# A change to a kernel

A Trainium2 kernel in raw Bass. Each change is traced through the code before it is run; then its result is given, and at the end why.

## The inputs

From the reference program:

~~~python
kernel_name = 'mk_recurrent_d4_jaxref_r8_c3e849'
~~~

The reference program's inputs, by name, type and shape:

~~~text
L0_attn_hidden_states: float32 [16, 256, 128]
L0_attn_alpha: float32 [1, 1, 128]
L0_attn_fc_w: float32 [128, 128]
L0_attn_fc_b: float32 [128]
L0_attn_fc_r_w: float32 [128, 128]
L0_attn_fc_r_b: float32 [128]
L0_attn_fc_i_w: float32 [128, 128]
L0_attn_fc_i_b: float32 [128]
L0_attn_fc_gate_w: float32 [128, 128]
L0_attn_fc_gate_b: float32 [128]
L0_attn_norm_w: float32 [128]
L0_attn_norm2_w: float32 [128]
L0_attn_mlp_gate_w: float32 [384, 128]
L0_attn_mlp_gate_b: float32 [384]
L0_attn_mlp_fc_w: float32 [384, 128]
L0_attn_mlp_fc_b: float32 [384]
L0_attn_out_w: float32 [128, 384]
L0_attn_out_b: float32 [128]
L0_ffn_wqkv: float32 [2, 128, 1536]
L0_ffn_q_scale: float32 [2, 64]
L0_ffn_k_scale: float32 [2, 64]
L0_ffn_wo: float32 [2, 512, 128]
L0_ffn_ln_g: float32 [2, 128]
L0_ffn_ln_b: float32 [2, 128]
L0_ffn_w1: float32 [2, 128, 682]
L0_ffn_b1: float32 [2, 682]
L0_ffn_w2: float32 [2, 341, 128]
L0_ffn_b2: float32 [2, 128]
L1_attn_w_attn: float32 [384, 128]
L1_attn_w_proj: float32 [128, 128]
L1_ffn_Wg: float32 [128, 8]
L1_ffn_bg: float32 [8]
L1_ffn_W1: float32 [8, 128, 512]
L1_ffn_b1: float32 [8, 512]
L1_ffn_W2: float32 [8, 512, 128]
L1_ffn_b2: float32 [8, 128]
L2_attn_Wqa: float32 [128, 64]
L2_attn_Wqb: float32 [64, 128]
L2_attn_Wkva: float32 [128, 32]
L2_attn_Wkvb: float32 [32, 64]
L2_attn_Wout: float32 [128, 128]
L2_attn_bout: float32 [128]
L2_ffn_W1: float32 [512, 128]
L2_ffn_b1: float32 [512]
L2_ffn_W2: float32 [128, 512]
L2_ffn_b2: float32 [128]
L3_attn_W_kv: float32 [128, 32]
L3_attn_g_kv: float32 [32]
L3_attn_W_kdec: float32 [32, 128]
L3_attn_W_vdec: float32 [32, 128]
L3_attn_W_q: float32 [128, 64]
L3_attn_W_qdec: float32 [64, 128]
L3_attn_W_krope: float32 [128, 512]
L3_attn_W_qrope: float32 [64, 512]
L3_attn_W_o: float32 [128, 128]
L3_ffn_w_freq_real: float32 [128, 128]
L3_ffn_w_freq_imag: float32 [128, 128]
L3_ffn_bias: float32 [128]
~~~

## The kernel

This version passes the check below. Parts that the changes do not touch are left out, as marked.

~~~python
from contextlib import ExitStack
import numpy as np
import concourse.bass as bass
from concourse import mybir
ALU = mybir.AluOpType
ACT = mybir.ActivationFunctionType
AX = mybir.AxisListType
F32 = mybir.dt.float32
BF16 = mybir.dt.bfloat16
I32, U32 = mybir.dt.int32, mybir.dt.uint32
P = 128
B, L = 16, 256
N = B * L
# ... lines 14 to 16 left out
H16, D8 = 16, 8
HP = H16 // 2
KEY_LAG, VALUE_LAG, VALUE_ROW, RING = 4, 6, 2, 4
# ... lines 20 to 23 left out
NEXP, EH = 8, 512
BIG = -1e30
CREDIT = 3
def const_cast():
    i = np.arange(P)
    ident = np.eye(P)
    causal = np.where(i[None, :] <= i[:, None], 0.0, BIG)
# ... lines 31 to 34 left out
    local_k0 = band(j, i[:, None])
    sel = np.zeros((P, H8 // 2, P))
# ... lines 37 to 45 stand in the diff
    return [("centre", np.eye(P) - 1.0 / P), ("mean", np.full((P, P), 1.0 / P)), ("block32", blk), ("identf", np.eye(P)),
            ("mean32", np.full((P, 32), 1.0 / 32)), ("ones", np.ones((P, P))),
# ... lines 48 to 57 left out
        both = -0.5 * np.concatenate([sign * a, a], 0).T
# ... lines 59 to 79 left out
def const_alibi():
# ... lines 81 to 86 left out
    hi = bf(v)
    mid = bf(v - hi)
    lo = v - hi - mid
    rows = np.stack([hi, mid, lo]).reshape(3, -1)
    ones = np.ones_like(rows)
    return np.concatenate([ones, -rows], 0), np.concatenate([rows, ones], 0)
def widths(parts):
    at, where = 0, {}
# ... lines 95 to 114 left out
W_MOEB = widths([("b1", NEXP * EH), ("b2", NEXP * P)])
# ... lines 116 to 120 left out
def pack(tile, where):
    def part(name, lo=0, n=None, rows=P):
        at, width = where[name]
# ... lines 124 to 128 left out
def at_least(eng, sem, value):
    if isinstance(value, int) and value <= 0:
        return
    eng.wait_ge(sem, value)
# ... lines 133 to 139 left out
def layer_norm(k, call, src, dst, shift=False, affine=None, gate=None, jobs=()):
    nc, s = k.nc, k.s
    base = call * NT
    cols = lambda t: slice(t * TILE, (t + 1) * TILE)
    places, bank, col = [], 6, 0
    for out, a, b in jobs:
        n = out.shape[-1]
        if col + n > TILE:
            bank, col = bank + 1, 0
# ... lines 149 to 151 left out
    with ExitStack() as ctx:
# ... lines 153 to 155 left out
        hs = ctx.enter_context(nc.sbuf_tensor(f"ln_hs{call}", [P, U, TILE], F32)) if shift else None
        block = ctx.enter_context(nc.Block())
        if shift or gate is not None:
            @block.gpsimd
            def _(pool):
                if shift:
                    rows = hs[64:128, :, :].rearrange("p u (b l) -> p (u b) l", l=L)
# ... lines 163 to 247 left out
def rms_norm(k, call, src, dst, weight, rows=P, mean="mean", before=None):
    nc, s = k.nc, k.s
    base = call * NT
    cols = lambda t: slice(t * TILE, (t + 1) * TILE)
# ... lines 252 to 260 left out
            def product(t):
                if before:
                    pe.wait_ge(s.rms_free, base + t + 1)
                    nc.tensor.matmul(k.ps[0:rows, t % U, :], before[0], before[1][:, cols(t)], start=True, stop=True
                                     ).then_inc(s.rms_product, 1)
# ... lines 266 to 301 left out
def feed_forward(k, call, units, src, chunks, gate_w, gate_b, value_w, value_b, out_w, out_b, resid, dst):
# ... lines 303 to 305 left out
    RH = 3 if value_w else 4
    with ExitStack() as ctx:
        gl = ctx.enter_context(nc.sbuf_tensor(f"ff_gl{call}", [P, RH, TILE], F32))
        hid = ctx.enter_context(nc.sbuf_tensor(f"ff_hid{call}", [P, RH, TILE], F32))
# ... lines 310 to 382 left out
def recurrent_mixer(k, w, work):
    nc, s = k.nc, k.s
    XN, S, Y = k.XN, k.S, k.Y
# ... lines 386 to 389 left out
    sp = outer.enter_context(nc.sbuf_tensor("mix_sp", [P, 6], F32))
# ... lines 391 to 486 left out
    first = 6
    last = first + (B - 1 - first) // slots * slots
# ... lines 489 to 495 left out
def done(i, lag):
    return min(max(i - lag + 1, 0), B) if isinstance(i, int) else i - lag + 1
def live(i, lag):
    return not isinstance(i, int) or 0 <= i - lag < B
LA_PAIRS = H8 // 2
LA_RING = 2
def local_attention(k, layer, w, rope, X0, Yd):
    nc, s, ps = k.nc, k.s, k.ps
    row0 = layer * B
    W65 = D64 + 1
    NS = 3
    HP8 = LA_PAIRS
    with ExitStack() as ctx:
# ... lines 509 to 523 left out
        nm = sb("nm", [P, 2, 2, HP8])
        nb = sb("nb", [P, 2, 2, HP8], BF16)
        m2 = sb("m2", [P, 2, P])
        mT = sb("mt", [P, NS, L], BF16)
        pr = sb("pr", [P, LA_RING, 2, 384])
        rec = sb("rec", [P, 2, 2])
        ot = sb("ot", [P, 2, HP8, P])
        oT = sb("oT", [P, HP8, L])
# ... lines 532 to 571 left out
            def product(i, n, p):
                if p == 0:
                    pe.wait_ge(s.la_shifted, 2 * (row0 + i + 1))
                at_least(pe, s.la_rot, 4 * (row0 + i) + p)
                t = p % 2
                nc.tensor.matmul(ps[:, 0, :], hs[:, n, t * P:(t + 1) * P], w("wq" if p < 2 else "wk"), start=True, stop=True
                                 ).then_inc(s.la_product, 1)
# ... lines 579 to 584 left out
                    m = nc.tensor.transpose(ps[:, 1, c * P:(c + 1) * P], qn[:, p % 2, c * P:(c + 1) * P], k.cf("identf"))
# ... lines 586 to 588 left out
            def scores(i, n, y):
                if y == 0:
                    pe.wait_ge(s.la_qk, 4 * (row0 + i + 1))
                at_least(pe, s.la_max, HP8 * (row0 + i) + y)
                for first, cols, lo, hi in ((0, 0, 0, P), (P, P, 64, L)):
                    for e in range(2):
                        q, kk = stack(n, 0, e, y), stack(n, 1, e, y)
                        nc.tensor.matmul(ps[:, 4 + e, cols:cols + hi - lo], q[:, first:first + P], kk[:, lo:hi],
                                         start=(cols == 0), stop=False, skip_group_check=True)
            def score_masks():
                for e in range(2):
                    nc.tensor.matmul(ps[:, 4 + e, 0:P], k.cb("ident"), k.cb("local_q0"), start=False, stop=False,
                                     skip_group_check=True)
                    m = nc.tensor.matmul(ps[:, 4 + e, P:P + 192], k.cb("ident"), k.cb("local_q1"), start=False, stop=True,
                                         skip_group_check=True)
                m.then_inc(s.la_score, 1)
            def keyed(i, n, y):
                if y == 0:
                    pe.wait_ge(s.la_mt, row0 + i + 1)
                at_least(pe, s.la_prob, HP8 * (row0 + i) + y)
                for keys, cols, lo, hi in ((P, 0, P, L), (0, P, 0, 192)):
                    for e in range(2):
                        q, kk = stack(n, 0, e, y), stack(n, 1, e, y)
                        nc.tensor.matmul(ps[:, 6 + e, cols:cols + hi - lo], kk[:, keys:keys + P], q[:, lo:hi],
                                         start=(cols == 0), stop=False, skip_group_check=True)
                for cols, lo, hi in ((0, P, L), (P, 0, 192)):
                    for e in range(2):
                        r = slice(64 * e, 64 * e + 64)
                        nc.tensor.matmul(ps[:, 6 + e, cols:cols + hi - lo], k.cb("sel", y * P, P)[r, :], mT[r, n, lo:hi],
                                         start=False, stop=False, skip_group_check=True)
            def keyed_masks():
                for e in range(2):
                    nc.tensor.matmul(ps[:, 6 + e, 0:P], k.cb("ident"), k.cb("local_k0", 0, P), start=False, stop=False,
                                     skip_group_check=True)
                    m = nc.tensor.matmul(ps[:, 6 + e, P:P + 192], k.cb("ident"), k.cb("local_k0"), start=False, stop=True,
                                         skip_group_check=True)
                m.then_inc(s.la_keyed, 1)
# ... lines 626 to 641 left out
                nc.tensor.matmul(ps[:, 2, :], hs[:, n, t * P:(t + 1) * P], w("wv"), start=True, stop=True
                                 ).then_inc(s.la_vprod, 1)
            def turn(i, half):
                b = row0 + i - 4
                pe.wait_ge(s.la_divided, 4 * b + 2 * (half + 1))
                at_least(pe, s.la_vread, 2 * (row0 + done(i - 1, 2)) + (half + 1 if live(i, 2) else 0))
                at_least(pe, s.la_turned, 2 * b + half)
                pe.nop(nofuse=True)
                for c in range(2):
                    for q in range(2):
                        at = c * L + q * P
                        m = nc.tensor.transpose(ps[:, 2, at:at + P], ot[:, q, 2 * half + c, :], k.cf("identf"))
                m.then_inc(s.la_turn, 1)
# ... lines 655 to 659 left out
                    m = nc.tensor.matmul(ps[:, 1, 0:L], w("wo", c * P, P), oT[:, c, :], start=(c == 0), stop=(c == 3))
# ... lines 661 to 667 left out
                    m = nc.tensor.transpose(ps[:, 1, q * P:(q + 1) * P], m2[:, q, :], k.cf("identf"))
# ... lines 669 to 701 left out
        def _(act):
            act.wait_ge(s.la_init, 4 * (layer + 1))
            def step(i, n):
                b = row0 + i
                for x in range(4):
# ... lines 707 to 718 left out
                    if live(i, row1):
                        p = (x - 1) % 4
                        r, nr = b - row1, (n - row1) % NS
# ... lines 722 to 748 left out
        def _(dve):
# ... lines 750 to 773 left out
            def negated(r):
# ... lines 775 to 778 left out
                to = m2[:].rearrange("p q (e c) -> p q e c", e=2)
# ... lines 780 to 794 left out
            def rotate(i, p):
# ... lines 796 to 800 left out
                to = heads(tb[:, p % 2, :])
# ... lines 802 to 809 left out
            def step(i, n):
                b = row0 + i
                for x in range(4):
                    if live(i, 5) and x == 1:
                        dve.wait_ge(s.la_out, b - 4)
                        cols = bass.ds((i - 5) * L, L)
                        nc.vector.tensor_tensor(Yd[:, cols], ps[:, 1, 0:L], X0[:, cols], ALU.add).then_inc(s.la_stored, 1)
# ... lines 817 to 828 left out
def attention(k, call, scale, stack_rows, rounds, product_at, value_from, value_w, out_w, out_b, make):
    nc, s, ps = k.nc, k.s, k.ps
    slots = 3
    row0 = call * B
    rd0, sd0, md0 = k.rounds, k.stack_dmas, k.max_dmas
    with ExitStack() as ctx:
        sb = lambda n, shape, dt=F32: ctx.enter_context(nc.sbuf_tensor(f"at{call}_{n}", shape, dt))
        a = Core()
        a.row0, a.rd0, a.slots = row0, rd0, slots
        make(a, sb)
# ... lines 839 to 845 stand in the diff
        V = sb("v", [P, slots, 2, 8, 64])
        m2 = sb("m2", [P, slots, 2, P])
        mh = sb("mh", [H16, L], a.dtype)
        ml = sb("ml", [H16, L], a.dtype) if split else None
        pr = sb("pr", [P, RING, 2, 384])
        raw = sb("raw", [P, 2, L])
# ... lines 852 to 858 stand in the diff
        block = ctx.enter_context(nc.Block())
        @block.sync
        def _(sp):
# ... lines 862 to 868 stand in the diff
                    at_least(sp, s.at_mrow, 16 * (md0 + nm * (i - 3)))
                    sp.nop(nofuse=True)
                    for part, t in ((0, mh), (1, ml)):
                        if t is not None:
                            for e in range(2):
                                r = 64 * e + stack_rows + part
# ... lines 875 to 895 stand in the diff
            rows_pipeline(sp, step, 5, slots)
        @block.gpsimd
        def _(pool):
            nc.gpsimd.memset(m2[:], 0.0).then_inc(s.at_init, 1)
# ... lines 900 to 904 left out
            def step(i, n):
                for x in range(HP):
                    a.pool_round(pool, i, n, x)
                r, nr = i + 1 - VALUE_ROW, (n + 1 - VALUE_ROW) % slots
                if live(i, VALUE_ROW - 1):
                    if live(i, VALUE_ROW - 1 + slots):
                        at_least(pool, s.at_vprod, row0 + r - slots + 1)
                    nc.gpsimd.tensor_copy(xv[:, nr, :], value_from[1][0:value_from[0], bass.ds(r * L, L)]
                                          ).then_inc(s.at_fetched, 1)
# ... lines 914 to 958 stand in the diff
                        m = nc.tensor.transpose(ps[:, 0, (2 * q + half) * P:(2 * q + half + 1) * P],
# ... lines 960 to 1013 stand in the diff
                if x == 0:
                    at_least(pe, s.at_raw, row0 + i)
                    pe.wait_ge(s.at_vread, row0 + i + 1)
                half, slot = x // 4, x // 2 % 2
                for q, cols, first in ((0, 0, 0), (1, 2 * P, P)):
                    for e in range(2):
                        j = 2 * e + x % 2
                        o = ps[32 * j:32 * j + 32, 1, half * L + first:(half + 1) * L]
                        m = nc.tensor.matmul(o, V[:, n, q, 4 * half + j, 24 * slot:24 * slot + 32], pr[:, x % RING, e, cols:cols + L - first],
                                             start=(q == 0 and slot == 0), stop=(q == 1 and slot == 1),
                                             skip_group_check=True)
                m.then_inc(s.at_attended, 1)
# ... lines 1026 to 1049 stand in the diff
                        if live(i, row):
                            values(i - row, (n - row) % slots, (x - VALUE_LAG) % HP)
                            values(i - row, (n - row) % slots, (x + 1 - VALUE_LAG) % HP)
            rows_pipeline(pe, step, 5, slots)
        @block.scalar
        def _(act):
            a.act_init(act)
# ... lines 1057 to 1063 stand in the diff
                    row = 3 + (x < KEY_LAG)
# ... lines 1065 to 1085 stand in the diff
                        act.wait_ge(s.at_vprod, r + 1)
# ... lines 1087 to 1094 stand in the diff
            nc.vector.memset(a.Ks[:], 1.0).then_inc(s.at_zeroed, 1)
            def step(i, n):
                b = row0 + i
                for x in range(HP):
                    if live(i, 2):
                        r = (n - 2) % slots
                        if isinstance(i, int) and i == 2 and x == 0:
                            dve.wait_ge(s.at_init, 4 * call + 1)
# ... lines 1103 to 1127 stand in the diff
                        nc.vector.reciprocal(rec[:], each[:, :, 16:18]).then_inc(s.at_rec, 1)
                        dve.wait_ge(s.at_rec, b - 3)
                        wide = [P, 16, 2, D8]
                        nc.vector.tensor_tensor(ot[:].rearrange("p q (g s d) -> p (q g) s d", s=2, d=D8),
                                                each[:, :, 0:16].rearrange("p g (s d) -> p g s d", d=D8),
                                                rec[:].unsqueeze(3).to_broadcast(wide), ALU.mult).then_inc(s.at_divided, 1)
# ... lines 1134 to 1136 left out
def split_stacks(k, a, sb, name):
    nc, s = k.nc, k.s
    a.dtype = BF16
    a.parts = sb("parts", [P, 3, 2 * L], BF16)
    a.res = sb("res", [P, 2 * L])
# ... lines 1142 to 1153 stand in the diff
    a.scratch_stores, a.stack_loads = scratch_stores, stack_loads
    a.wait_parts = lambda sp, i: sp.wait_ge(s.at_parts, a.row0 + i + 1)
    def leading(act, i, src):
        at_least(act, s.at_scratch, 32 * (a.row0 + i))
        nc.scalar.copy(a.parts[:, 0, :], src).then_inc(s.at_hi, 1)
# ... lines 1159 to 1162 left out
    def middle(act, i):
        act.wait_ge(s.at_res, a.row0 + i + 1)
        nc.scalar.copy(a.parts[:, 1, :], a.res[:]).then_inc(s.at_mid, 1)
    def last(pool, i):
        pool.wait_ge(s.at_mid, a.row0 + i + 1)
        nc.gpsimd.tensor_tensor(a.parts[:, 2, :], a.res[:], a.parts[:, 1, :], ALU.subtract).then_inc(s.at_parts, 1)
    a.leading, a.rest, a.middle, a.last = leading, rest, middle, last
def alibi_attention(k, w, alibi):
    nc, s, ps = k.nc, k.s, k.ps
    def make(a, sb):
# ... lines 1173 to 1175 left out
        parts = [(j, c, slice(32 * j + 64 * c, 32 * j + 64 * c + 6)) for j in range(2) for c in range(2)]
# ... lines 1177 to 1184 left out
        def fill(sp):
            sp.wait_ge(s.alibi_cast, 1)
            for j, c, r in parts:
                sp.dma_start((a.Qs, a.Ks)[j][64 * c + 48:64 * c + 54, :, :],
                             rows16[r, :].unsqueeze(1).to_broadcast([6, a.slots, half])).then_inc(s.alibi_loaded, 16)
            sp.wait_ge(s.alibi_loaded, 128)
        a.fill_constant_rows = fill
        def cast(act):
            act.wait_ge(s.alibi_loaded, 64)
            nc.scalar.copy(rows16[:], k.Y[:, 0:half]).then_inc(s.alibi_cast, 1)
        a.act_init = cast
        def product(i, r):
            nc.tensor.matmul(ps[:, 0, 0:L], w("wq"), k.XN[:, bass.ds(i * L, L)], start=True, stop=True)
# ... lines 1198 to 1216 stand in the diff
        split_stacks(k, a, sb, "rope8")
        ta, tb, tq = sb("ta", [P, 2, L]), sb("tb", [P, 2, L]), sb("tq", [P, 2, L])
        a.load_constant_rows = a.fill_constant_rows = a.act_init = nothing
        def product(i, r):
            nc.tensor.matmul(ps[:, 0, 0:L], fold[:, 2 * r, :], k.XN[:, bass.ds(i * L, L)], start=True, stop=True)
            return nc.tensor.matmul(ps[:, 0, L:2 * L], fold[:, 2 * r + 1, :], k.XN[:, bass.ds(i * L, L)], start=True, stop=True)
        a.product = product
        def vector_round(dve, i, n, x):
            if x in (3, 4):
                r = x - 3
                dve.wait_ge(s.at_product, a.rd0 + 2 * i + r + 1)
                at_least(dve, s.at_sum, 2 * i + r - 1)
                nc.vector.tensor_tensor(ta[:, r, :], ps[:, 0, 0:L], w("cos"), ALU.mult)
                nc.vector.tensor_tensor(tb[:, r, :], ps[:, 0, L:2 * L], w("sin"), ALU.mult).then_inc(s.at_used, 1)
# ... lines 1231 to 1233 left out
        def pool_round(pool, i, n, x):
            if live(i, 0) and x in (4, 5):
                r = x - 4
                pool.wait_ge(s.at_used, a.rd0 + 2 * i + r + 1)
                at_least(pool, s.at_res, a.row0 + i)
                nc.gpsimd.tensor_tensor(tq[:, r, :], ta[:, r, :], tb[:, r, :], ALU.add).then_inc(s.at_sum, 1)
# ... lines 1240 to 1242 left out
        def act_round(act, i, n, x):
            if x == 5:
                act.wait_ge(s.at_sum, 2 * i + 2)
                a.leading(act, i, tq[:].rearrange("p a t -> p (a t)"))
# ... lines 1247 to 1256 stand in the diff
        qk = sb("parts", [P, 2, 5, L])
# ... lines 1258 to 1266 stand in the diff
        def wait_parts(sp, i):
            sp.wait_ge(s.at_content, i + 1)
            sp.nop(nofuse=True)
            sp.wait_ge(s.at_sum, 2 * B + 4 * (i + 1))
        a.wait_parts = wait_parts
        def product(i, r):
            x = k.XN[:, bass.ds(i * L, L)]
            o = ps[:, 4 + r % 2, :]
            if r == 0:
                nc.tensor.matmul(o[:, 0:L], fold[:, 0:P], x, start=True, stop=True)
                return nc.tensor.matmul(o[:, L:2 * L], w("kd", rows=32), kvn[0:32, bass.ds(i * L, L)], start=True, stop=True)
            c = (r - 1) % 2
            src = fold[:, P:5 * P] if r < 3 else w("kr")
            nc.tensor.matmul(o[:, 0:L], src[:, c * P:(c + 1) * P], x, start=True, stop=True)
            return nc.tensor.matmul(o[:, L:2 * L], src[:, (c + 2) * P:(c + 3) * P], x, start=True, stop=True)
        a.product = product
        def act_round(act, i, n, x):
            if x == 2:
                act.wait_ge(s.at_product, a.rd0 + 5 * i + 1)
                at_least(act, s.at_scratch, 32 * (a.row0 + i))
                nc.scalar.copy(qk[:, :, 0, :], ps[:, 4, :].rearrange("p (a t) -> p a t", a=2)).then_inc(s.at_content, 1)
        a.act_round = act_round
# ... lines 1289 to 1314 left out
def experts(k, wgate, weights, both):
    nc, s, ps = k.nc, k.s, k.ps
    NCH = N // P
    XT = NCH + NEXP - 1
    XN = k.XN
# ... lines 1320 to 1323 left out
    with ExitStack() as ctx:
        sb = lambda n, shape, dt=F32: ctx.enter_context(nc.sbuf_tensor(f"moe_{n}", shape, dt))
        bias = sb("bias", [P, W_MOEB[1]])
# ... lines 1327 to 1331 left out
        scores = sb("scores", [NEXP, N])
# ... lines 1333 to 1335 left out
        at = sb("at", [P, NCH, NEXP])
# ... lines 1337 to 1397 left out
                        m = nc.tensor.transpose(ps[:, 1 + t % 7, q * P:(q + 1) * P], XN[:, at_:at_ + P], k.cf("identf"))
# ... lines 1399 to 1403 left out
                nc.tensor.matmul(ps[:, 0, n:2 * n], k.cf("before"), flat, start=True, stop=True
                                 ).then_inc(s.moe_prefix, 1)
# ... lines 1406 to 1463 left out
        first = 4
# ... lines 1465 to 1525 left out
                        nc.tensor.transpose(ps[:, n, 0:P], xin[:, n, :], k.cf("identf")).then_inc(s.moe_turned, 1)
# ... lines 1527 to 1585 left out
                        m = nc.tensor.transpose(ps[:, t, q * P:(q + 1) * P], xs[:, 4 * t + q, :], k.cf("identf"))
# ... lines 1587 to 1593 left out
    nc, s, ps = k.nc, k.s, k.ps
# ... lines 1595 to 1599 left out
        hi = ctx.enter_context(nc.sbuf_tensor(f"tern_hi{call}", [P, n], F32))
# ... lines 1601 to 1624 left out
    nc, ps = k.nc, k.ps
    done = k.folds
# ... lines 1627 to 1642 left out
    nc, s, ps = k.nc, k.s, k.ps
    base = call * NT
    cols = lambda t: slice(t * TILE, (t + 1) * TILE)
# ... lines 1646 to 1668 left out
class Signals:
    def __init__(self, new):
# ... lines 1671 to 1746 left out
        self.la_turned = new("la_turned")
        self.la_out = new("la_out")
# ... lines 1749 to 1755 stand in the diff
        self.at_vprod = new("at_vprod")
        self.at_fetched = new("at_fetched")
        self.at_used = new("at_used")
        self.at_product = new("at_product")
        self.at_vread = new("at_vread")
        self.at_max = new("at_max")
        self.at_score = new("at_score")
        self.at_shift = new("at_shift")
        self.at_mh = new("at_mh")
        self.at_mt = new("at_mt")
        self.at_mrow = new("at_mrow")
        self.at_prob = new("at_prob")
        self.at_divided = new("at_divided")
        self.at_attended = new("at_attended")
        self.at_raw = new("at_raw")
        self.at_turn = new("at_turn")
        self.at_back = new("at_back")
        self.at_turned = new("at_turned")
        self.at_zeroed = new("at_zeroed")
        self.at_stored = new("at_stored")
        self.at_out = new("at_out")
# ... lines 1777 to 1814 left out
        self.fold = new("fold")
# ... lines 1816 to 1821 left out
def program(nc, x, cast, conf, rope0, alibi_q, alibi_k, l0a, l0f0, l0f1, l1, moe, moeb, l2, l3, out):
    with ExitStack() as ctx:
# ... lines 1824 to 1827 left out
        k.X, k.XN, k.S, k.Y = (sb(n, [P, N]) for n in ("x", "xn", "s", "y"))
# ... lines 1829 to 1831 left out
        k.cb, k.cf = pack(castt, CAST[0]), pack(conft, CONF[0])
        k.ps = ctx.enter_context(nc.psum_tensor("ps", [P, 8, TILE], F32))
        k.shifts = k.rounds = k.stack_dmas = k.max_dmas = k.folds = 0
        raw = k.Y[:, 0:CAST[1]]
        stack = ExitStack()
        with stack:
            new = lambda n, shape, dt=F32: stack.enter_context(nc.sbuf_tensor(n, shape, dt))
            f0, f1, r0 = new("w_l0f0", [P, W_L0F[1]]), new("w_l0f1", [P, W_L0F[1]]), new("w_l0t", [P, W_L0T[1]])
            with nc.sbuf_tensor("w_l0a", [P, W_L0A[1]], F32) as a0:
# ... lines 1841 to 1943 left out
        at, n = where[0][name]
# ... lines 1945 to 1949 left out
def chunked(a, rows=P):
# ... lines 1951 to 1954 left out
    out, at = [], 0
# ... lines 1956 to 1982 left out
        wq, wk, wv = np.split(a["wqkv"][l], 3, 1)
# ... lines 1984 to 1991 left out
    wq, wk, wv = np.split(a["w_attn"], 3, 0)
# ... lines 1993 to 2019 left out
~~~

## The check

Each version is built for the chip and then run in the instruction-level simulator with its race detector on. The run must end, and the outputs must be finite and agree with the reference within bounds. A version can fail by a data race, a semaphore race, a deadlock, NaN or inf, wrong values, a read of memory that it has not written, or a refusal by the build. The simulator fills memory that was never written with NaN and refuses most reads of bytes that still belong to an earlier tile. The race detector takes semaphore waits and drains, with what follows from them, as order. Queue order serves between TensorE's matmuls and transposes, except in the row-tile case below; on another engine it does not order a compute instruction's write after an earlier compute instruction's read, whatever the distance. It also counts as data races, when nothing orders them, two engines on one PSUM bank and 32-partition quadrant, reads included; two matmuls from different row tiles of one tiling mode into one bank and quadrant; and two Pool instructions in which different Q7 cores both read or both write the same 16 partitions, the cores being counted from each operand's start partition. A wait on an engine's compute instruction covers its earlier compute instructions. Most reads of SBUF or PSUM bytes last written under another tensor's name are refused, padding included.

## Change 1, to the kernel above

~~~diff
--- before.py
+++ after.py
@@ -37,9 +37,10 @@
     for r in range(0, P, 32):
         for y in range(H8 // 2):
             sel[r + y, y] = 1.0
+    crossed = [(name + "_x", np.roll(a, P // 2, 0)) for name, a in (("causal_q", causal), ("causal_k", causal.T))]
     parts = [("ident", ident), ("causal_q", causal), ("causal_k", causal.T), ("local_q0", local_q0),
              ("local_q1", local_q1), ("local_k0", local_k0), ("sel", sel.reshape(P, -1))]
-    return parts
+    return parts + crossed
 def const_f32():
     c = np.arange(P)
     blk = (c[:, None] // 32 == c[None, :] // 32).astype(np.float64)
@@ -839,7 +840,18 @@
         split = a.dtype == BF16
         nm = 4 if split else 2
         last = stack_rows + nm // 2
-        deep = 2 if split else 1
+        deep = split
+        def score_bank(n, x):
+            return 2 + 2 * ((n + 2 * x) % 3) if deep else 2
+        def keyed_bank(n, x):
+            return 2 + 2 * ((n + 2 * x + 1) % 3) if deep else 6
+        def until(i, x, first, back):
+            u = HP * i + x - first - back + 1
+            return HP * row0 + (min(max(u, 0), HP * B) if isinstance(i, int) else u)
+        def scored_until(i, x, back):
+            return until(i, x, 2 * HP, back)
+        def keyed_until(i, x, back):
+            return until(i, x, 3 * HP + KEY_LAG, back)
         xv = sb("xv", [value_from[0], slots, L])
         a.Qs = sb("qs", [P, slots, HP * L], a.dtype)
         a.Ks = sb("ks", [P, slots, HP * L], a.dtype)
@@ -852,7 +864,7 @@
         rec = sb("rec", [P, 16, 2])
         ot = sb("ot", [P, 2, P])
         oT = sb("oT", [P, L])
-        nst = len(a.stack_loads(0))
+        nst = len(a.stack_loads(0, 0))
         k.rounds += rounds * B
         k.stack_dmas += nst * B
         k.max_dmas += nm * B
@@ -862,7 +874,22 @@
             a.load_constant_rows(sp)
             sp.wait_ge(s.at_zeroed, call + 1)
             a.fill_constant_rows(sp)
+            def load_half(i, n, g):
+                r, nr = i - 1, (n - 1) % slots
+                sem = (s.at_stacked0, s.at_stacked1)[g]
+                if g == 0:
+                    sp.wait_ge(s.at_scratch, 32 * (row0 + r + 1))
+                    sp.nop(nofuse=True)
+                at_least(sp, sem, 16 * (sd0 + nst * r))
+                sp.nop(nofuse=True)
+                if live(i, 1 + slots):
+                    at_least(sp, s.at_keyed, HP * (row0 + r - slots) + HP // 2 * (g + 1))
+                    sp.nop(nofuse=True)
+                for dst, src in a.stack_loads(nr, g):
+                    sp.dma_start(dst, src).then_inc(sem, 16)
             def step(i, n):
+                if live(i, 1):
+                    load_half(i, n, 0)
                 if live(i, 3):
                     sp.wait_ge(s.at_mt, row0 + i - 2)
                     sp.nop(nofuse=True)
@@ -875,21 +902,14 @@
                                 sp.dma_start(a.Qs[r:r + 1, n, :].rearrange("o (h t) -> o h t", t=L),
                                              t[8 * e:8 * e + 8, :]).then_inc(s.at_mrow, 16)
                 if live(i, 1):
-                    r, nr = i - 1, (n - 1) % slots
-                    sp.wait_ge(s.at_scratch, 32 * (row0 + r + 1))
-                    sp.nop(nofuse=True)
-                    at_least(sp, s.at_stacked, 16 * (sd0 + nst * r))
-                    sp.nop(nofuse=True)
-                    if live(i, 1 + slots):
-                        at_least(sp, s.at_keyed, HP * (row0 + r - slots + 1))
-                        sp.nop(nofuse=True)
-                    for dst, src in a.stack_loads(nr):
-                        sp.dma_start(dst, src).then_inc(s.at_stacked, 16)
+                    load_half(i, n, 1)
                 if live(i, 0):
                     a.wait_parts(sp, i)
                     sp.nop(nofuse=True)
                     if live(i, slots):
-                        at_least(sp, s.at_stacked, 16 * (sd0 + nst * (i - slots + 1)))
+                        at_least(sp, s.at_stacked0, 16 * (sd0 + nst * (i - slots + 1)))
+                        sp.nop(nofuse=True)
+                        at_least(sp, s.at_stacked1, 16 * (sd0 + nst * (i - slots + 1)))
                         sp.nop(nofuse=True)
                     for dst, src in a.scratch_stores(n):
                         sp.dma_start(dst, src).then_inc(s.at_scratch, 16)
@@ -914,45 +934,49 @@
             rows_pipeline(pool, step, 5, slots)
         @block.tensor
         def _(pe):
-            def earlier(i, x):
+            def bank_free(i, x):
                 if not isinstance(i, int):
                     return
+                at_least(pe, s.at_divided, row0 + done(i - (x <= 6), 4))
                 at_least(pe, s.at_turned, row0 + done(i - (x <= 0), 5))
-                at_least(pe, s.at_mt, row0 + done(i - (x <= 1), 3))
+                at_least(pe, s.at_mt, row0 + done(i - (x <= 0), 3))
                 at_least(pe, s.at_stored, row0 + done(i - (x <= 2), 5))
-                at_least(pe, s.at_vread, row0 + done(i - (x <= 5), VALUE_ROW))
-                if deep == 2:
+                at_least(pe, s.at_vread, row0 + done(i - (x <= 2), VALUE_ROW))
+                if deep:
                     at_least(pe, s.at_used, rd0 + rounds * done(i - (x <= 4), 0))
             def product(i, n, r):
-                if deep == 2 and r == 0:
-                    earlier(i, 3)
+                if deep and r == 0:
+                    bank_free(i, 3)
                     at_least(pe, s.at_stored, row0 + done(i, 5))
-                at_least(pe, s.at_used, rd0 + rounds * i + (r if deep == 2 else max(r - 1, 0)))
+                    at_least(pe, s.at_vread, row0 + done(i, VALUE_ROW))
+                at_least(pe, s.at_used, rd0 + rounds * i + (r if deep else max(r - 1, 0)))
                 a.product(i, r).then_inc(s.at_product, 1)
             def shifts(i, n):
-                earlier(i, 1)
+                bank_free(i, 0)
+                at_least(pe, s.at_divided, row0 + done(i - 1, 4))
                 pe.wait_ge(s.at_max, HP * (row0 + i - 2))
+                pe.nop(nofuse=True)
+                for q in range(2):
+                    m = nc.tensor.transpose(ps[:, 0, L + q * P:L + (q + 1) * P], m2[:, n, q, :], k.cf("identf"))
+                m.then_inc(s.at_shift, 1)
+            def value_rows(i, n):
+                bank_free(i, 2)
+                pe.wait_ge(s.at_fetched, row0 + done(i, VALUE_ROW))
+                at_least(pe, s.at_mt, row0 + done(i, 3))
                 at_least(pe, s.at_turned, row0 + done(i, 5))
                 pe.nop(nofuse=True)
                 for q in range(2):
-                    m = nc.tensor.transpose(ps[:, 0, q * P:(q + 1) * P], m2[:, n, q, :], k.cf("identf"))
-                m.then_inc(s.at_shift, 1)
-            def value_rows(i, n):
-                earlier(i, 5)
-                pe.wait_ge(s.at_fetched, row0 + done(i, VALUE_ROW))
-                if deep == 2:
+                    m = nc.tensor.matmul(ps[:, 0, L + q * P:L + (q + 1) * P], xv[:, n, q * P:(q + 1) * P], value_w,
+                                         start=True, stop=True)
+                m.then_inc(s.at_vprod, 1)
+            def turn(i):
+                bank_free(i, 6)
+                pe.wait_ge(s.at_raw, row0 + i - 3)
+                if deep:
                     at_least(pe, s.at_used, rd0 + rounds * done(i, 0))
                 else:
                     at_least(pe, s.at_stored, row0 + done(i, 5))
-                pe.nop(nofuse=True)
-                for q in range(2):
-                    m = nc.tensor.matmul(ps[:, 0, q * P:(q + 1) * P], xv[:, n, q * P:(q + 1) * P], value_w,
-                                         start=True, stop=True)
-                m.then_inc(s.at_vprod, 1)
-            def turn(i):
-                earlier(i, 7)
-                pe.wait_ge(s.at_raw, row0 + i - 3)
-                at_least(pe, s.at_vread, row0 + done(i, VALUE_ROW))
+                    at_least(pe, s.at_vread, row0 + done(i, VALUE_ROW))
                 pe.nop(nofuse=True)
                 for q in range(2):
                     for half in range(2):
@@ -960,54 +984,71 @@
                                                 raw[:, half, q * P:(q + 1) * P], k.cf("identf"))
                 m.then_inc(s.at_turn, 1)
             def turn_back(i):
-                earlier(i, 0)
+                bank_free(i, 0)
                 pe.wait_ge(s.at_divided, row0 + i - 4)
                 pe.nop(nofuse=True)
                 for q in range(2):
                     m = nc.tensor.transpose(ps[:, 0, q * P:(q + 1) * P], ot[:, q, :], k.cf("identf"))
                 m.then_inc(s.at_back, 1)
             def output(i):
-                earlier(i, 2)
+                bank_free(i, 2)
                 pe.wait_ge(s.at_turned, row0 + i - 4)
                 at_least(pe, s.at_mt, row0 + done(i, 3))
+                pe.nop(nofuse=True)
                 nc.tensor.matmul(ps[:, 0, 0:L], out_w, oT[:], start=True, stop=True).then_inc(s.at_out, 1)
             def stacks(n, x, e, rows):
                 r, c = slice(64 * e, 64 * e + rows), slice(x * L, (x + 1) * L)
                 return a.Qs[r, n, c], a.Ks[r, n, c]
+            def quarter_masks(bank, name):
+                for c in range(2):
+                    for e in range(2):
+                        r = slice(64 * e, 64 * e + 64)
+                        rows = k.cb(name if c == e else name + "_x")[r, :]
+                        out = ps[64 * c:64 * c + 64, bank + e, 0:3 * P].rearrange("p (b t) -> p b t", t=P)[:, 0:3:2, :]
+                        m = nc.tensor.matmul(out, k.cb("ident", 64 * e, 64)[r, :], rows.unsqueeze(1).to_broadcast([64, 2, P]),
+                                             start=False, stop=True, skip_group_check=True)
+                return m
             def scores(i, n, x):
-                u = HP * (row0 + i) + x
                 if x == 0:
-                    pe.wait_ge(s.at_stacked, 16 * (sd0 + nst * (i + 1)))
-                at_least(pe, s.at_max, u - deep + 1)
+                    pe.wait_ge(s.at_stacked0, 16 * (sd0 + nst * (i - 1)))
+                if x == HP // 2:
+                    pe.wait_ge(s.at_stacked1, 16 * (sd0 + nst * (i - 1)))
+                if deep:
+                    at_least(pe, s.at_prob, keyed_until(i, x, 2))
+                    if isinstance(i, int):
+                        at_least(pe, s.at_max, scored_until(i, x, 3))
+                else:
+                    at_least(pe, s.at_max, scored_until(i, x, 1))
+                pe.nop(nofuse=True)
+                bank = score_bank(n, x)
                 for block_q, cols, keys in ((0, 0, P), (P, P, 2 * P)):
-                    for e in range(2):
-                        q, kk = stacks(n, x, e, stack_rows)
-                        o = ps[:, 2 + 2 * (x % deep) + e, :]
-                        nc.tensor.matmul(o[:, cols:cols + keys], q[:, block_q:block_q + P], kk[:, 0:keys],
-                                         start=(cols == 0), stop=False, skip_group_check=True)
-            def masks(i, n, x):
-                for e in range(2):
-                    o = ps[:, 2 + 2 * (x % deep) + e, :]
-                    for cols in (0, 2 * P):
-                        m = nc.tensor.matmul(o[:, cols:cols + P], k.cb("ident"), k.cb("causal_q"), start=False,
-                                             stop=(cols > 0), skip_group_check=True)
-                m.then_inc(s.at_score, 1)
+                    for c in range(2):
+                        for e in range(2):
+                            q, kk = stacks((n - 2) % slots, x, e, stack_rows)
+                            nc.tensor.matmul(ps[64 * c:64 * c + 64, bank + e, cols:cols + keys],
+                                             q[:, block_q + 64 * c:block_q + 64 * c + 64], kk[:, 0:keys],
+                                             start=(cols == 0), stop=False, skip_group_check=True)
+                quarter_masks(bank, "causal_q").then_inc(s.at_score, 1)
             def keyed(i, n, x):
-                u = HP * (row0 + i) + x
-                if x == 0:
-                    pe.wait_ge(s.at_mrow, 16 * (md0 + nm * (i + 1)))
-                at_least(pe, s.at_prob, u)
+                row, p = 3 + (x < KEY_LAG), (x - KEY_LAG) % HP
+                if p == 0:
+                    pe.wait_ge(s.at_mrow, 16 * (md0 + nm * (i - row + 1)))
+                if deep:
+                    at_least(pe, s.at_max, scored_until(i, x, 1))
+                    if isinstance(i, int):
+                        at_least(pe, s.at_prob, keyed_until(i, x, 3))
+                else:
+                    at_least(pe, s.at_prob, keyed_until(i, x, 1))
+                pe.nop(nofuse=True)
+                bank = keyed_bank(n, x)
                 for keys, cols, first in ((0, 0, 0), (P, 2 * P, P)):
-                    for e in range(2):
-                        q, kk = stacks(n, x, e, last)
-                        nc.tensor.matmul(ps[:, 6 + e, cols:cols + L - first], kk[:, keys:keys + P], q[:, first:L],
-                                         start=(cols == 0), stop=False, skip_group_check=True)
-            def keyed_masks():
-                for e in range(2):
-                    for cols in (0, 2 * P):
-                        m = nc.tensor.matmul(ps[:, 6 + e, cols:cols + P], k.cb("ident"), k.cb("causal_k"), start=False,
-                                             stop=(cols > 0), skip_group_check=True)
-                m.then_inc(s.at_keyed, 1)
+                    for c in range(2):
+                        for e in range(2):
+                            q, kk = stacks((n - row) % slots, p, e, last)
+                            nc.tensor.matmul(ps[64 * c:64 * c + 64, bank + e, cols:cols + L - first],
+                                             kk[:, keys + 64 * c:keys + 64 * c + 64], q[:, first:L],
+                                             start=(cols == 0), stop=False, skip_group_check=True)
+                quarter_masks(bank, "causal_k").then_inc(s.at_keyed, 1)
             def values(i, n, x):
                 u = HP * (row0 + i) + x
                 pe.wait_ge(s.at_prob, u + 1)
@@ -1026,24 +1067,20 @@
             def step(i, n):
                 for x in range(HP):
                     if live(i, 2):
-                        scores(i - 2, (n - 2) % slots, x)
-                    row = 3 + (x < KEY_LAG)
-                    if live(i, row):
-                        keyed(i - row, (n - row) % slots, (x - KEY_LAG) % HP)
-                        keyed_masks()
-                    if live(i, 2):
-                        masks(i - 2, (n - 2) % slots, x)
+                        scores(i, n, x)
+                    if live(i, 3 + (x < KEY_LAG)):
+                        keyed(i, n, x)
                     if live(i, 5) and x == 0:
                         turn_back(i)
-                    if live(i, 3) and x == 1:
+                    if live(i, 3) and x == 0:
                         shifts(i, n)
                     if live(i, 5) and x == 2:
                         output(i)
-                    if live(i, 0) and x in product_at:
-                        product(i, n, product_at[x])
-                    if live(i, VALUE_ROW) and x == 5:
+                    if live(i, VALUE_ROW) and x == 2:
                         value_rows(i, (n - VALUE_ROW) % slots)
-                    if live(i, 4) and x == 7:
+                    for r in product_at.get(x, ()) if live(i, 0) else ():
+                        product(i, n, r)
+                    if live(i, 4) and x == 6:
                         turn(i)
                     if x % 2 == 0:
                         row = 3 + (x < VALUE_LAG)
@@ -1057,7 +1094,7 @@
             def step(i, n):
                 b = row0 + i
                 for x in range(HP):
-                    if live(i, 4) and x == (VALUE_LAG + 8) % HP:
+                    if live(i, 4) and x == 5:
                         act.wait_ge(s.at_attended, HP * (b - 3))
                         at_least(act, s.at_turn, b - 4)
                         nc.scalar.copy(raw[:].rearrange("p a t -> p (a t)"), ps[:, 1, :]).then_inc(s.at_raw, 1)
@@ -1065,21 +1102,16 @@
                     if live(i, row):
                         p = (x - KEY_LAG) % HP
                         u = HP * (b - row) + p
+                        at = keyed_bank(n, x)
                         act.wait_ge(s.at_keyed, u + 1)
                         at_least(act, s.at_attended, u - RING + 1)
-                        nc.scalar.activation(pr[:, p % RING, :, :], ps[:, 6:8, 0:384], ACT.Exp, scale=scale
+                        nc.scalar.activation(pr[:, p % RING, :, :], ps[:, at:at + 2, 0:384], ACT.Exp, scale=scale
                                              ).then_inc(s.at_prob, 1)
-                    if live(i, 0):
-                        a.act_round(act, i, n, x)
-                    if live(i, 5) and x == 0:
-                        act.wait_ge(s.at_back, b - 4)
-                        at_least(act, s.at_out, b - 5)
-                        nc.scalar.copy(oT[:], ps[:, 0, 0:L]).then_inc(s.at_turned, 1)
-                    if live(i, 3) and x == 1:
+                    if live(i, 3) and x == 0:
                         act.wait_ge(s.at_shift, b - 2)
                         at_least(act, s.at_mrow, 16 * (md0 + nm * (i - 3)))
-                        nc.scalar.copy(mh[:], ps[0:H16, 0, 0:L]).then_inc(s.at_mh if split else s.at_mt, 1)
-                    if live(i, VALUE_ROW) and x == 5:
+                        nc.scalar.copy(mh[:], ps[0:H16, 0, L:2 * L]).then_inc(s.at_mh if split else s.at_mt, 1)
+                    if live(i, VALUE_ROW) and x == 2:
                         r = b - VALUE_ROW
                         if isinstance(i, int) and i == VALUE_ROW:
                             act.wait_ge(s.at_init, 4 * (call + 1))
@@ -1087,8 +1119,18 @@
                         if live(i, VALUE_ROW + slots):
                             at_least(act, s.at_attended, HP * (r - slots + 1))
                         to = V[:, (n - VALUE_ROW) % slots, :, :, :].rearrange("p q i (s c) -> p (q i s) c", c=32)
-                        nc.scalar.copy(to[:, :, 0:D8], ps[:, 0, 0:L].rearrange("p (g d) -> p g d", d=D8)
+                        nc.scalar.copy(to[:, :, 0:D8], ps[:, 0, L:2 * L].rearrange("p (g d) -> p g d", d=D8)
                                        ).then_inc(s.at_vread, 1)
+                    if live(i, 5) and x == 2:
+                        act.wait_ge(s.at_out, b - 4)
+                        to = k.S[:, bass.ds((i - 5) * L, L)]
+                        if out_b is None:
+                            m = nc.scalar.copy(to, ps[:, 0, 0:L])
+                        else:
+                            m = nc.scalar.activation(to, ps[:, 0, 0:L], ACT.Identity, bias=out_b)
+                        m.then_inc(s.at_stored, 1)
+                    if live(i, 0):
+                        a.act_round(act, i, n, x)
             rows_pipeline(act, step, 5, slots)
         @block.vector
         def _(dve):
@@ -1103,25 +1145,22 @@
                         dve.wait_ge(s.at_score, HP * (b - 2) + x + 1)
                         if x == 0:
                             at_least(dve, s.at_shift, b - 1 - slots)
-                        m = 2 + 2 * (x % deep)
-                        nc.vector.tensor_reduce(m2[:, r, 0, x:16:8], ps[:, m:m + 2, 0:128], AX.X, ALU.max, negate=True)
-                        nc.vector.tensor_reduce(m2[:, r, 1, x:16:8], ps[:, m:m + 2, 128:384], AX.X, ALU.max, negate=True
+                        at = score_bank(n, x)
+                        nc.vector.tensor_reduce(m2[:, r, 0, x:16:8], ps[:, at:at + 2, 0:128], AX.X, ALU.max, negate=True)
+                        nc.vector.tensor_reduce(m2[:, r, 1, x:16:8], ps[:, at:at + 2, 128:384], AX.X, ALU.max, negate=True
                                                 ).then_inc(s.at_max, 1)
-                    if split and live(i, 3) and x == 1:
+                    if split and live(i, 3) and x == 0:
                         dve.wait_ge(s.at_mh, b - 2)
                         at_least(dve, s.at_mrow, 16 * (md0 + nm * (i - 3)))
-                        nc.vector.tensor_tensor(ml[:], ps[0:H16, 0, 0:L], mh[:], ALU.subtract).then_inc(s.at_mt, 1)
+                        nc.vector.tensor_tensor(ml[:], ps[0:H16, 0, L:2 * L], mh[:], ALU.subtract).then_inc(s.at_mt, 1)
+                    if live(i, 5) and x == 0:
+                        dve.wait_ge(s.at_back, b - 4)
+                        at_least(dve, s.at_mt, row0 + done(i, 3))
+                        at_least(dve, s.at_out, b - 5)
+                        nc.vector.tensor_copy(oT[:], ps[:, 0, 0:L]).then_inc(s.at_turned, 1)
                     if live(i, 0):
                         a.vector_round(dve, i, n, x)
-                    if live(i, 5) and x == 2:
-                        dve.wait_ge(s.at_out, b - 4)
-                        to = k.S[:, bass.ds((i - 5) * L, L)]
-                        if out_b is None:
-                            m = nc.vector.tensor_copy(to, ps[:, 0, 0:L])
-                        else:
-                            m = nc.vector.tensor_scalar(to, ps[:, 0, 0:L], out_b, None, ALU.add)
-                        m.then_inc(s.at_stored, 1)
-                    if live(i, 4) and x == 7:
+                    if live(i, 4) and x == 6:
                         dve.wait_ge(s.at_turn, b - 3)
                         at_least(dve, s.at_back, b - 4)
                         each = ps[:, 0, :].rearrange("p (g c) -> p g c", c=32)
@@ -1142,12 +1181,12 @@
     scr = nc.dram_tensor(f"scratch_{name}", (a.slots, 2, 3, P, L), BF16)
     def scratch_stores(n):
         return [(scr[n, j].rearrange("s p t -> p s t"), a.parts[:, :, j * L:(j + 1) * L]) for j in range(2)]
-    def stack_loads(n):
-        loads = []
+    def stack_loads(n, g):
+        loads, w = [], HP // 2 * L
         for e in range(2):
-            cols = slice(e * HP * L, (e + 1) * HP * L)
+            cols = slice((2 * e + g) * w, (2 * e + g + 1) * w)
             q, kk = (scr[n, j].rearrange("s (d h) t -> (s d) (h t)", h=H16)[:, cols] for j in range(2))
-            at = lambda stack, lo, hi: stack[64 * e + lo:64 * e + hi, n, :]
+            at = lambda stack, lo, hi: stack[64 * e + lo:64 * e + hi, n, g * w:(g + 1) * w]
             loads += [(at(a.Qs, 0, 24), q[0:24]), (at(a.Qs, 24, 40), q[0:16]), (at(a.Qs, 40, 48), q[0:8])]
             loads += [(at(a.Ks, 8 * j, 8 * j + 8), kk[8 * m:8 * m + 8]) for j, m in enumerate((0, 0, 0, 1, 1, 2))]
         return loads
@@ -1198,19 +1237,19 @@
             return nc.tensor.matmul(ps[:, 0, L:2 * L], w("wk"), k.XN[:, bass.ds(i * L, L)], start=True, stop=True)
         a.product = product
         def act_round(act, i, n, x):
-            if x == 3:
+            if x == 4:
                 act.wait_ge(s.at_product, a.rd0 + i + 1)
                 a.leading(act, i, ps[:, 0, :])
             if x == 5:
                 a.middle(act, i)
         a.act_round = act_round
         def vector_round(dve, i, n, x):
-            if x == 3:
+            if x == 4:
                 a.rest(dve, i, ps[:, 0, :]).then_inc(s.at_res, 1)
                 dve.wait_ge(s.at_res, a.row0 + i + 1)
                 nc.vector.sem_inc(s.at_used, 1)
         a.vector_round = vector_round
-    attention(k, 0, float(1 / np.sqrt(8.0)), 54, 1, {3: 0}, (P, k.XN), w("wv"), w("wo"), None, make)
+    attention(k, 0, float(1 / np.sqrt(8.0)), 54, 1, {4: (0,)}, (P, k.XN), w("wv"), w("wo"), None, make)
 def rope8_attention(k, w, fold):
     nc, s, ps = k.nc, k.s, k.ps
     def make(a, sb):
@@ -1247,10 +1286,10 @@
             if x == 6:
                 a.middle(act, i)
         a.act_round = act_round
-    attention(k, 1, float(D8 ** -0.5), 48, 2, {3: 0, 4: 1}, (P, k.XN), fold[:, 4, :], w("wo"), w("bo"), make)
+    attention(k, 1, float(D8 ** -0.5), 48, 2, {3: (0,), 4: (1,)}, (P, k.XN), fold[:, 4, :], w("wo"), w("bo"), make)
 def latent_attention(k, w, fold, kvn):
     nc, s, ps = k.nc, k.s, k.ps
-    PRODUCTS = {2: 0, 3: 1, 4: 2, 5: 3, 6: 4}
+    PRODUCTS = {2: (0, 1), 4: (2, 3), 6: (4,)}
     def make(a, sb):
         a.dtype = F32
         ta, tb = sb("ta", [P, 2, 2 * L]), sb("tb", [P, 2, 2 * L])
@@ -1258,9 +1297,10 @@
         scr = nc.dram_tensor("scratch_latent", (a.slots, 2, 5 * P, L), F32)
         def scratch_stores(n):
             return [(scr[n, j].rearrange("(c p) t -> p c t", p=P), qk[:, j, :, :]) for j in range(2)]
-        def stack_loads(n):
-            return [((a.Qs, a.Ks)[j][64 * e:64 * e + 40, n, :],
-                     scr[n, j].rearrange("(d h) t -> d (h t)", h=H16)[:, e * HP * L:(e + 1) * HP * L])
+        def stack_loads(n, g):
+            w = HP // 2 * L
+            return [((a.Qs, a.Ks)[j][64 * e:64 * e + 40, n, g * w:(g + 1) * w],
+                     scr[n, j].rearrange("(d h) t -> d (h t)", h=H16)[:, (2 * e + g) * w:(2 * e + g + 1) * w])
                     for j in range(2) for e in range(2)]
         a.scratch_stores, a.stack_loads = scratch_stores, stack_loads
         a.load_constant_rows = a.fill_constant_rows = a.act_init = nothing
@@ -1749,7 +1789,8 @@
         self.la_stored = new("la_stored")
         self.la_table = new("la_table")
         self.at_parts = new("at_parts")
-        self.at_stacked = new("at_stacked")
+        self.at_stacked0 = new("at_stacked0")
+        self.at_stacked1 = new("at_stacked1")
         self.at_scratch = new("at_scratch")
         self.at_keyed = new("at_keyed")
         self.at_init = new("at_init")
~~~

### Trace

1. Hunks in diff order.
- `const_cast`: adds `causal_q_x`, `causal_k_x` (masks rolled by 64 partitions).
- `deep = split`; `score_bank`/`keyed_bank` rotate bank pairs 2/4/6; adds `until` helpers.
- `nst` now counts one half of the loads.
- Sync: `load_half` on `at_stacked0/1`, waits on `at_keyed`; scratch stores wait on both.
- PE: `bank_free`; shifts and value rows move to bank 0 columns L:2L; `turn` moves to x=6.
- PE: scores, keyed and masks become 64-partition tiles (`c` column half, `e` row half).
- PE step: new x positions; `product_at` holds tuples.
- ACT: raw copy at x=5, Exp reads `keyed_bank`, store moves in, `oT` copy moves out, `act_round` goes last.
- DVE: `score_bank`; `ml` and `oT` at x=0; divide at x=6.
- `stack_loads(n, g)`; alibi product at x=4; latent `PRODUCTS` paired; new semaphores.

2. Mask values. The stationary operand is `ident` columns 64e..64e+63, rows 64e..64e+63, a 64×64 identity. For c==e, rows r of `causal_q` are mask rows 64c+j. For c!=e the rolled copy gives row 64e+j-64 mod 128, which is 64c+j. The view `[:, 0:3:2, :]` covers columns 0:128 and 256:384, the old mask columns. The values agree.

3. Row tiles and zero regions. Can two row tiles write one bank? Row half e always writes `bank + e`, in scores, keyed and masks alike. All pair bases are even, so banks 2/4/6 only see e=0 and banks 3/5/7 only e=1. `start=(cols == 0)` is issued once per c. The Trainium skill, "PSUM — Partial Sum Buffer", says a first matmul clears bits only on the quadrants it writes, so c=1 leaves c=0's bits alone. The second block finds clear bits and overwrites; the masks accumulate. With latent's 40 or 41 rows the operands still start at 0 or 64.

4. Bank rotation. Score sequence: t=8i+x, and 2t mod 3 = (i+2x) mod 3 since 16 ≡ 1. This matches `(n + 2x) % 3` if n = i mod 3; `rows_pipeline` is left out. The score pair at t was used by keyed at t-2 (2(t-2)+1 ≡ 2t) and by score at t-3. `at_prob >= keyed_until(i,x,2)` = 8i+x-28-2+1 counts Exps through t-2; at i=4, x=0 this is 3, covering t=28,29,30. The keyed pair at t was score's at t-1, and `at_max >= scored_until(i,x,1)` = t-16 covers it. In dynamic trips score t-3 is covered by keyed(t-1)'s wait, which counts through t-2. Keyed t-3 is covered by scores(t), whose wait counts through t-2. DVE reads pair k while ACT reads k+1. No shared bank.

5. Half loads. `scores` waits `16*(sd0+nst*(i-1))`: at i=2 that is 16·nst, row 0. `load_half` for row r at step r+1 overwrites the slot of row r-3. For g=0 it waits keyed pairs 0..3 of that row, done at step r, x=4..7. For g=1 it waits pairs 4..7, done at step r+1, x=0..3. Each half first waits for the full earlier count on its semaphore, so one batch is in flight per semaphore. The `mrow` DMA sits between the halves and needs `at_mt` from x=0, which needs nothing later from the sync engine. It writes rows `stack_rows+part` of slot n. Row i-3's scores finished before `shifts` (`at_max`). Row i-6's keyed reads were covered by the g=1 wait two steps earlier.

6. Bank 0, step i steady state.
- x=0: `turn_back` waits `at_divided >= b-4`, the divide of step i-1. `shifts` now writes L:2L directly after. DVE reads `ps[:, 0, 0:L]` for `oT` only after `at_mt >= row0+done(i,3)`. That follows the `mh` copy, and `ml` when split, both of which follow `at_shift`.
- In the split case `ml` increments `at_mt` and DVE waits on its own earlier increment, which is satisfiable.
- x=2: `output` waits `at_turned >= b-4` and `at_mt`; `value_rows` follows at once with the same waits. ACT takes V first (`at_vprod`), then the store (`at_out`), so both PE writes are complete before either read.
- For i ≥ 18 there are no value rows and only `output` writes. For i<5 there is no output.
- Deep products wait `at_stored` and `at_vread` of step i. `turn` waits `at_used` of step i, or `at_stored` and `at_vread` when not deep.
- Deep tail, i=16,17 (static if `rows_pipeline` unrolls the tail): `bank_free(i,6)` supplies `at_stored` and `at_vread` with `done(i, …)`.
- Dynamic deep trips: `at_used` of step i follows the product that waited on both. Each handover has a wait.

7. `raw` and `values`. Values of row i-4 run at x=0,2,4 (`row = 3 + (x < 6)`), pairs 2..7; pairs 0,1 ran at x=6 of the previous step. ACT at x=5 waits `at_attended >= 8(b-3)`, reached at PE x=4. `turn` at x=6 waits `at_raw >= b-3`. `values` pair 0 of row i-3, also at x=6, waits `at_raw >= row0+(i-3)`, the same count. The raw copy waits `at_turn >= b-4`, the previous turn. No cycle forms, since PE x=4 values need Exps from x≤3.

8. Alibi at x=4. The product sits at PE x=4, `leading` at ACT x=4, `rest` at DVE x=4, `middle` at x=5. `turn` at x=6 needs `at_used`, given at DVE x=4. `bank_free(i,3)` asks `at_used` for `done(i-1,0)` = i only. The waits inside `rest` are left out.

9. Rope. Product r=1 at x=4 waits `at_used` from DVE x=3. ACT reads of bank 0 end at x=2, before r=0's waits pass.

10. Latent pairing, the strongest suspicion. Products write banks `4 + r % 2`. r=1 at x=2 waits `at_used >= rd0+5i`; r=2 and r=3 at x=4 wait +1 and +2; r=4 at x=6 waits +3. Could DVE's consumption of r=1 lie behind a later PE instruction? Latent's `vector_round` and `pool_round` (lines 1289 to 1314) are left out. Products now come at or before their old x; r=0 (x=2), r=2 (x=4) and r=4 (x=6) are unchanged. r=3 at PE x=4 needs two `at_used` increments of this step. In the old order r=3 at x=5 needed the same two, and r=2 at x=4 needed one. A deadlock would need the second increment to sit at DVE x≥5, behind `at_score` of x=5. r=1 was formerly produced at x=3, so a consumer at x=3 or x=4 only needs scores already issued. If those lines iterate over `PRODUCTS`, the new tuples would matter there; the printed lines do not decide it. The bank waits are numerically the old ones. The printed `act_round` at x=2 still follows product 0.

11. Moved store. ACT `Identity` with an SBUF bias pointer and a dynamic `bass.ds` destination is a legal operand set for ScalarE. `oT` overwrite on DVE waits `at_out >= b-5`. The `ot` overwrite waits `at_back >= b-4`, met at x=0. The last store is at i=20, inside the block. SBUF growth is 256 columns in the bf16 cast tile, about 512 bytes; the total cannot be formed. One semaphore is added.

12. Semaphore exactness. `at_stacked0/1` are waited on only at multiples of 16·nst, by PE and sync. The next batch is issued after sync has itself seen the full count. `sd0` advances by `nst*B` per call for both semaphores alike.

13. Weighing. No certain fault appears in the printed lines. The riskiest new access is the DVE read of `ps[:, 0, 0:L]` beside ACT's `mh` copy and PE's `shifts` in bank 0, closed by `at_least(dve, s.at_mt, row0 + done(i, 3))`. Remaining risks, in order: a race or deadlock in latent's unprinted rounds, a row-tile conflict from mixed tile sizes, and a build objection to the broadcast mask matmul. The forecast is a pass.

Verdict before the run: it passes the check (chance of passing: 66 in 100).

### Result

The version passed the check. It also gave the right result on a Trainium2 chip.

## Why change 1 passed

A near version failed with a data race:

~~~text
PsumBankConflict: PSUM bank conflict (core 0): DVE READ(ps) and the earlier Activation READ(ps) both use PSUM bank 0, partitions 0-31, and nothing orders them: the earlier instruction is Activation instruction #867 and engine DVE is only synchronized with Activation instructions through #866.
Prior Instruction I-15004 : ACT TensorCopy wait:S[at_back]>=1 out=[dt.float32@at0_oT_set:[[256, 128], [1, 256]]] in=[dt.float32@ps_set:[[4096, 128], [1, 256]]]  update:S[at_turned]++1
[cut]
~~~

From that version to this one (the hunks that bear on the fault; 5 others are left out):

~~~diff
--- before.py
+++ after.py
@@ -1107,8 +1112,4 @@
                         at_least(act, s.at_mrow, 16 * (md0 + nm * (i - 3)))
                         nc.scalar.copy(mh[:], ps[0:H16, 0, L:2 * L]).then_inc(s.at_mh if split else s.at_mt, 1)
-                    if live(i, 5) and x == 0:
-                        act.wait_ge(s.at_back, b - 4)
-                        at_least(act, s.at_out, b - 5)
-                        nc.scalar.copy(oT[:], ps[:, 0, 0:L]).then_inc(s.at_turned, 1)
                     if live(i, VALUE_ROW) and x == 2:
                         r = b - VALUE_ROW
@@ -1145,14 +1154,11 @@
                         at_least(dve, s.at_mrow, 16 * (md0 + nm * (i - 3)))
                         nc.vector.tensor_tensor(ml[:], ps[0:H16, 0, L:2 * L], mh[:], ALU.subtract).then_inc(s.at_mt, 1)
+                    if live(i, 5) and x == 0:
+                        dve.wait_ge(s.at_back, b - 4)
+                        at_least(dve, s.at_mt, row0 + done(i, 3))
+                        at_least(dve, s.at_out, b - 5)
+                        nc.vector.tensor_copy(oT[:], ps[:, 0, 0:L]).then_inc(s.at_turned, 1)
                     if live(i, 0):
                         a.vector_round(dve, i, n, x)
-                    if live(i, 5) and x == 2:
-                        dve.wait_ge(s.at_out, b - 4)
-                        to = k.S[:, bass.ds((i - 5) * L, L)]
-                        if out_b is None:
-                            m = nc.vector.tensor_copy(to, ps[:, 0, 0:L])
-                        else:
-                            m = nc.vector.tensor_scalar(to, ps[:, 0, 0:L], out_b, None, ALU.add)
-                        m.then_inc(s.at_stored, 1)
                     if live(i, 4) and x == 6:
                         dve.wait_ge(s.at_turn, b - 3)
~~~

The tightest place is PSUM bank 0 at `x == 0`, now read in both halves. The deciding rule, in the message and in the Trainium skill, "PSUM — Partial Sum Buffer": two engines on one bank and quadrant collide, reads and disjoint columns included.

The near version kept `nc.scalar.copy(oT[:], ps[:, 0, 0:L])` on ACT, directly after the `mh` copy. I-15004 is that copy: `at0_oT`, `at_back>=1`, so `b - 4` = 1, step 5 of the first call. The DVE read is cut from the message. It is likely the `ml` subtract on `ps[0:H16, 0, L:2 * L]`, whose `at_mh` wait reaches the `mh` copy (#866) but not the next ACT instruction (#867).

The original kernel had the same ACT copy, issued at `x == 0` ahead of the `mh` copy at `x == 1`, so `ml`'s `at_mh` wait covered it; `shifts` also waited on `at_least(pe, s.at_turned, row0 + done(i, 5))` and `ml` followed `shifts`. The change dropped that wait from `shifts`; the line now stands in `value_rows`.

This version moves the copy to `nc.vector.tensor_copy(oT[:], ps[:, 0, 0:L])`, so both reads are on one engine; that move closes the reported pair. `at_least(dve, s.at_mt, row0 + done(i, 3))` orders the moved copy after `shifts` and ACT's `mh` read. It matters most when `split` is false, where no `at_mh` wait precedes the copy (removal not run).

The trace in hindsight. Step 6 decided it, placing the `oT` read on DVE behind `at_mt`; step 13 named that access as riskiest. For the near version's pair the closer is the move to DVE rather than that wait. Step 6 lists tail trips 16 and 17; `turn` also runs at 18 and 19, where `bank_free(i, 6)` waits likewise. Steps 4 and 6 rested on the left-out `rows_pipeline`, step 8 on `rest`, step 10 on latent's unprinted rounds, step 11 on an unformed space total. The pass settles step 13's doubts for the build and the race detector: latent rounds, mixed tile sizes, broadcast mask matmul. The separate chip run gave the right result.

To carry over. When a change puts two results into different columns of one PSUM bank in the same round, list every ACT and DVE read of that bank and check that each cross-engine pair is ordered. A wait on one ACT instruction does not cover the one issued after it.
